# A change to a kernel

A Trainium2 kernel in Tile for eight cores. Each change is traced through the code before it is run; then its result is given, and at the end why.

## The inputs

From the reference program:

~~~python
kernel_name = 'mk_xattn_ffn_d1_seqx_r4_a4984a'
~~~

The reference program's inputs, by name, type and shape, before any split over the cores:

~~~text
x: bfloat16 [16, 128, 512]
ctx_2048: bfloat16 [16, 128, 512]
L0_xattn_Wq: bfloat16 [128, 128]
L0_xattn_bq: bfloat16 [128]
L0_xattn_Wk: bfloat16 [128, 128]
L0_xattn_bk: bfloat16 [128]
L0_xattn_Wv: bfloat16 [128, 128]
L0_xattn_bv: bfloat16 [128]
L0_xattn_Wo: bfloat16 [128, 128]
L0_xattn_bo: bfloat16 [128]
L0_ffn_gate_w: bfloat16 [32, 512]
L0_ffn_w_gate_proj: bfloat16 [32, 192, 512]
L0_ffn_w_up_proj: bfloat16 [32, 192, 512]
L0_ffn_w_down_proj: bfloat16 [32, 512, 192]
~~~

## The kernel

This version passes the check below.

~~~python
import contextlib
import itertools
import numpy as np
import ml_dtypes
import concourse.bass as bass
import concourse.tile as tile
from concourse import mybir
F32 = mybir.dt.float32
BF = mybir.dt.bfloat16
ALU = mybir.AluOpType
AF = mybir.ActivationFunctionType
GROUPS = [list(range(8))]
def input_shard_spec():
    ax = ("core_a", "core_b", "hbm")
    return {
        "x": (ax, None, None),
        "ctx_2048": (ax, None, None),
        "L0_ffn_w_gate_proj": (ax, None, None),
        "L0_ffn_w_up_proj": (ax, None, None),
        "L0_ffn_w_down_proj": (ax, None, None),
    }
CAP = 56
def _tables():
    inv = 1.0 / 10000.0 ** (np.arange(0, 16, 2, dtype=np.float32) / 16)
    f = np.arange(512, dtype=np.float32)[:, None] * inv[None, :]
    pos = np.concatenate([f, f], axis=-1)
    c = np.arange(128) % 16
    cs = np.concatenate([np.cos(pos)[:, c].T, np.sin(pos)[:, c].T], axis=1).astype(np.float32)
    P = np.zeros((128, 128), np.float32)
    for o in range(128):
        j = o % 16
        if j < 8:
            P[o, o + 8] = -1.0
        else:
            P[o, o - 8] = 1.0
    heads = np.repeat(np.eye(8, dtype=np.float32), 16, axis=0)
    tri = np.triu(np.ones((128, 128), np.float32), 1)
    cst = np.concatenate([np.eye(128, dtype=np.float32), P.T, tri, heads], axis=1)
    iota = np.repeat(np.arange(1, CAP + 1, dtype=np.float32), 32)[None, :]
    bf = ml_dtypes.bfloat16
    return cs.astype(bf), cst.astype(bf), iota.astype(bf)
def kernel(tc, ins, outs):
    nc = tc.nc
    out = outs[0]
    cs_np, cst_np, iota_np = _tables()
    cs_d = nc.inline_tensor(cs_np)
    cst_d = nc.inline_tensor(cst_np)
    iota_d = nc.inline_tensor(iota_np)
    with (
        tc.tile_pool(name="const", bufs=1) as cp,
        tc.tile_pool(name="work", bufs=2) as wp,
        tc.psum_pool(name="ps_av", bufs=1) as ps_av,
        tc.psum_pool(name="ps_ms", bufs=3) as ps_ms,
        contextlib.ExitStack() as stk,
    ):
        ps_sc = stk.enter_context(tc.psum_pool(name="ps_sc", bufs=2))
        def ms(shape, dt, nm):
            return ps_ms.tile(shape, dt, name=nm, tag="ms")
        x_sb = [cp.tile([128, 512], BF, name=f"x_sb{b}") for b in range(2)]
        c_sb = [cp.tile([128, 512], BF, name=f"c_sb{b}") for b in range(2)]
        cst = cp.tile([128, 392], BF, name="cst")
        cs = cp.tile([128, 1024], BF, name="cs")
        wnat = [cp.tile([128, 128], BF, name=f"wnat{n}") for n in range(4)]
        bias_bf = cp.tile([128, 4], BF, name="bias_bf")
        gw_nat = cp.tile([32, 512], BF, name="gw_nat")
        iota = cp.tile([128, CAP, 32], BF, name="iota")
        nat = cp.tile([128, 9216], BF, name="nat", tag="nat")
        wg_nat = nat[:, 0:3072].rearrange("p (a h) -> p a h", a=6)
        wu_nat = nat[:, 3072:6144].rearrange("p (a h) -> p a h", a=6)
        wd_nat = nat[:, 6144:9216].rearrange("p (k e i) -> p k e i", k=4, e=4)
        W = [ins["L0_xattn_" + k] for k in ("Wq", "Wk", "Wv", "Wo")]
        B_ = [ins["L0_xattn_" + k] for k in ("bq", "bk", "bv", "bo")]
        nc.sync.dma_start(x_sb[0][:], ins["x"][0])
        nc.scalar.dma_start(cst[:], cst_d[:, :])
        nc.gpsimd.dma_start(wnat[0][:], W[0][:, :])
        nc.sync.dma_start(c_sb[0][:], ins["ctx_2048"][0])
        nc.scalar.dma_start(wnat[1][:], W[1][:, :])
        nc.gpsimd.dma_start(bias_bf[:, 1:2], B_[1][:].unsqueeze(1))
        nc.gpsimd.dma_start(bias_bf[:, 0:1], B_[0][:].unsqueeze(1))
        nc.sync.dma_start(cs[:], cs_d[:, :])
        nc.scalar.dma_start(wnat[2][:], W[2][:, :])
        nc.sync.dma_start(x_sb[1][:], ins["x"][1])
        nc.sync.dma_start(c_sb[1][:], ins["ctx_2048"][1])
        nc.sync.dma_start(wnat[3][:], W[3][:, :])
        nc.sync.dma_start(bias_bf[:, 2:3], B_[2][:].unsqueeze(1))
        nc.sync.dma_start(bias_bf[:, 3:4], B_[3][:].unsqueeze(1))
        def load_experts(after):
            wgf = ins["L0_ffn_w_gate_proj"][:, :, :].rearrange("e i h -> (e i) h")
            wuf = ins["L0_ffn_w_up_proj"][:, :, :].rearrange("e i h -> (e i) h")
            ds = [
                nc.sync.dma_start(gw_nat[:], ins["L0_ffn_gate_w"][:, :]),
                nc.sync.dma_start(wg_nat, wgf.rearrange("(a p) h -> p a h", p=128)),
                nc.sync.dma_start(wu_nat, wuf.rearrange("(a p) h -> p a h", p=128)),
            ]
            for e in range(4):
                ds.append(nc.sync.dma_start(
                    wd_nat[:, :, e, :], ins["L0_ffn_w_down_proj"][e].rearrange("(k p) i -> p k i", p=128)
                ))
            ds.append(nc.sync.dma_start(
                iota[:].rearrange("p s e -> p (s e)"), iota_d[:, :].to_broadcast([128, CAP * 32])
            ))
            tc.add_manual_dep(
                ds[0].ins, after.ins.name,
                mybir.DependencyInfo(mybir.DependencyClass.Sync, mybir.DependencyReason.DATA),
                reason="expert weights after the attention inputs",
            )
            for d in ds[1:]:
                tc.add_manual_dep(
                    d.ins, ds[0].ins.name,
                    mybir.DependencyInfo(mybir.DependencyClass.NoSync, mybir.DependencyReason.DATA),
                    reason="order",
                )
        ident = cst[:, 0:128]
        mhalf = cp.tile([128, 1], F32, name="mhalf")
        nc.vector.memset(mhalf[:], -0.5)
        warm = cp.tile([128, 2], F32, name="warm")
        nc.vector.memset(warm[:], 1.0)
        nc.gpsimd.tensor_tensor(warm[:, 0:1], warm[:, 1:2], mhalf[:], op=ALU.pow)
        wz = cp.tile([128, 512], BF, name="wz")
        nc.vector.memset(wz[:], 0.0)
        wzp = ps_sc.tile([128, 2, 512], F32, name="wzp", tag="sc")
        def busy(n, dst=None):
            w = 512 if dst is None else 288
            for _ in range(n):
                nc.tensor.matmul(wzp[:, 0, :] if dst is None else dst[:, 0:w], wz[:, 0:128], wz[:, 0:w], start=True, stop=True)
        busy(7)
        warm2 = cp.tile([128, 1], F32, name="warm2")
        nc.scalar.activation(warm2[:], mhalf[:], AF.Exp)
        bias = cp.tile([128, 4], F32, name="bias")
        par = cp.tile([128, 8], F32, name="par")
        nc.vector.tensor_copy(par[:], cst[:, 384:392])
        E_ = mybir.EngineType
        def ln_stats(src):
            st = wp.tile([128, 6], F32, name="ln_st", tag="ln_st")
            mv = wp.tile([128, 2], F32, name="ln_mv", tag="ln_mv")
            ve = wp.tile([128, 1], F32, name="ln_ve", tag="ln_ve")
            rs = wp.tile([128, 1], F32, name="ln_rs", tag="ln_rs")
            nc.vector.bn_stats(st[:], src)
            nc.vector.bn_aggr(mv[:], st[:])
            nc.vector.tensor_scalar_add(ve[:], mv[:, 1:2], 1e-5)
            nc.gpsimd.tensor_tensor(rs[:], ve[:], mhalf[:], op=ALU.pow)
            return mv, rs
        def ln_apply(dst, src, mr):
            nc.vector.tensor_scalar(dst, src, mr[0][:, 0:1], mr[1][:], op0=ALU.subtract, op1=ALU.mult)
        qkT = [cp.tile([128, 256], BF, name=f"qkT{n}") for n in range(2)]
        voT = [cp.tile([128, 128], BF, name=f"voT{n}") for n in range(2)]
        brot = cp.tile([128, 2], F32, name="brot")
        xn = [cp.tile([128, 512], BF, name=f"xn{b}") for b in range(2)]
        gwT = cp.tile([128, 4, 32], BF, name="gwT")
        bov = cp.tile([128, 1], F32, name="bov")
        def evac(eng, dst, src):
            if eng == "a":
                nc.scalar.copy(dst, src)
            else:
                nc.vector.tensor_copy(dst, src)
        def prep_qk(n):
            wps = ms([128, 256], F32, "wps")
            nc.tensor.matmul(wps[:], wnat[n][:], cst[:, 0:256], start=True, stop=True)
            nc.scalar.copy(qkT[n][:], wps[:])
        def prep_vo(n, eng):
            wps = ms([128, 128], F32, "wps2")
            nc.tensor.matmul(wps[:], wnat[2 + n][:], ident, start=True, stop=True)
            evac(eng, voT[n][:], wps[:])
        def proj(wi, src):
            p0 = ms([128, 512], F32, "p0")
            nc.tensor.matmul(p0[:], qkT[wi][:, 0:128], src, start=True, stop=True)
            p1 = ms([128, 512], F32, "p1")
            nc.tensor.matmul(p1[:], qkT[wi][:, 128:256], src, start=True, stop=True)
            return p0, p1
        def bias_act(wi, ps):
            a0 = wp.tile([128, 512], BF, name="a0", tag="a0", bufs=1)
            a1 = wp.tile([128, 512], BF, name="a1", tag="a1", bufs=1)
            nc.scalar.activation(a0[:], ps[0][:], AF.Identity, bias=bias[:, wi : wi + 1])
            nc.scalar.activation(a1[:], ps[1][:], AF.Identity, bias=brot[:, wi : wi + 1])
            return a0, a1
        def rot_act(a, r):
            t0 = wp.tile([128, 512], BF, name="u0", tag="u0", bufs=1)
            t1 = wp.tile([128, 512], BF, name="u1", tag="u1", bufs=1)
            nc.vector.tensor_tensor(t0[:], a[0][:], cs[:, 0:512], op=ALU.mult)
            nc.vector.tensor_tensor(t1[:], a[1][:], cs[:, 512:1024], op=ALU.mult)
            nc.vector.tensor_add(r[:], t0[:], t1[:])
        def rot_dve(wi, ps, r):
            t0 = wp.tile([128, 512], F32, name="t0", tag="t0", bufs=1)
            t1 = wp.tile([128, 512], F32, name="t1", tag="t1", bufs=1)
            nc.vector.scalar_tensor_tensor(t0[:], ps[0][:], bias[:, wi : wi + 1], cs[:, 0:512], op0=ALU.add, op1=ALU.mult)
            last = nc.vector.scalar_tensor_tensor(t1[:], ps[1][:], brot[:, wi : wi + 1], cs[:, 512:1024], op0=ALU.add, op1=ALU.mult)
            nc.vector.tensor_add(r[:], t0[:], t1[:])
            return last
        def mask(qr, qm, h0, h1, eng=None):
            for h in range(h0, h1):
                (eng or nc.vector).tensor_scalar_mul(qm[:, h, :], qr[:], par[:, h : h + 1])
        def v_mm(b):
            vps = ms([128, 4, 128], F32, "vps")
            for st in range(4):
                nc.tensor.matmul(vps[:, st, :], c_sb[b][:, st * 128 : st * 128 + 128], voT[0][:], start=True, stop=True)
            return vps
        def v_evac(va, vps, eng):
            evac(eng, va[:, :, :, 0:16], vps[:].rearrange("p s (h c) -> p s h c", c=16))
        kr = [cp.tile([128, 512], BF, name=f"kr{b}") for b in range(2)]
        qr = cp.tile([128, 512], BF, name="qr")
        qm = [cp.tile([128, 8, 512], BF, name=f"qm{b}") for b in range(2)]
        va = [cp.tile([128, 4, 8, 17], BF, name=f"va{b}") for b in range(2)]
        on = [cp.tile([128, 4, 8, 16], BF, name=f"on{b}") for b in range(2)]
        keep = [0]
        def attention(b):
            steps = [(hp, st) for hp in range(4) for st in range(4)]
            scs = {}
            def scores(n):
                hp, st = steps[n]
                sc = ps_sc.tile([128, 2, 512], F32, name="sc", tag="sc")
                busy(keep[0], sc[:, 0, :])
                for j in range(2):
                    nc.tensor.matmul(
                        sc[:, j, :], kr[b][:, st * 128 : st * 128 + 128], qm[b][:, 2 * hp + j, :], start=True, stop=True
                    )
                scs[n] = sc
            scores(0)
            scores(1)
            av = None
            for n, (hp, st) in enumerate(steps):
                pt = wp.tile([128, 2, 512], BF, name="pt", tag="pt", bufs=3)
                nc.scalar.activation(pt[:], scs.pop(n)[:], AF.Exp, scale=0.25)
                yield
                if n + 2 < 16:
                    scores(n + 2)
                if st == 0:
                    av = ps_av.tile([128, 4, 2, 17], F32, name="av", tag="av")
                for j in range(2):
                    h = 2 * hp + j
                    for tt in range(4):
                        nc.tensor.matmul(
                            av[:, tt, j, :], pt[:, j, tt * 128 : tt * 128 + 128], va[b][:, st, h, :],
                            start=(st == 0 and j == 0 and tt == 0), stop=(st == 3 and j == 1 and tt == 3),
                            skip_group_check=True,
                        )
                yield
                if st == 3:
                    rd = wp.tile([128, 4, 2, 1], F32, name="rd", tag="rd")
                    nc.vector.reciprocal(rd[:], av[:, :, :, 16:17])
                    nc.vector.tensor_tensor(
                        on[b][:, :, 2 * hp : 2 * hp + 2, :], av[:, :, :, 0:16],
                        rd[:].to_broadcast([128, 4, 2, 16]), op=ALU.mult,
                    )
        x1 = [cp.tile([128, 512], F32, name=f"x1_{b}") for b in range(2)]
        x2 = [cp.tile([128, 512], BF, name=f"x2_{b}") for b in range(2)]
        S = [cp.tile([128, CAP, 32], BF, name=f"S{b}") for b in range(2)]
        WS = cp.tile([128, 64, 32], BF, name="WS")
        WST = [cp.tile([128, 16, 128], BF, name=f"WST{b}") for b in range(2)]
        wbs = [cp.tile([128, 32], BF, name=f"wb{b}") for b in range(2)]
        def post(b):
            otp = ms([128, 512], BF, "otp")
            for tt in range(4):
                nc.tensor.transpose(otp[:, tt * 128 : tt * 128 + 128], on[b][:, tt].rearrange("p h c -> p (h c)"), ident)
            oT = wp.tile([128, 512], BF, name="oT", tag="oT", bufs=1)
            nc.vector.tensor_copy(oT[:], otp[:])
            yield
            pp = ms([128, 512], F32, "pp")
            nc.tensor.matmul(pp[:], voT[1][:], oT[:], start=True, stop=True)
            nc.vector.scalar_tensor_tensor(x1[b][:], pp[:], bov[:], x_sb[b][:], op0=ALU.add, op1=ALU.add)
            mr = ln_stats(x1[b][:])
            yield
            yield
            ln_apply(x2[b][:], x1[b][:], mr)
            yield
            tps = ms([128, 4, 128], BF, "tps")
            for k in range(4):
                nc.tensor.transpose(tps[:, k, :], x2[b][:, k * 128 : k * 128 + 128], ident)
            x2T = wp.tile([128, 4, 128], BF, name="x2T", tag="x2T", bufs=1)
            nc.vector.tensor_copy(x2T[:], tps[:])
            yield
            lps = ms([128, 64], F32, "lps")
            for k in range(4):
                nc.tensor.matmul(lps[:, 0:32], x2T[:, k, :], gwT[:, k, :], start=k == 0, stop=k == 3)
            lg = wp.tile([128, 32], F32, name="lg", tag="lg")
            nc.vector.tensor_copy(lg[:], lps[:, 0:32])
            m8 = wp.tile([128, 8], F32, name="m8", tag="m8")
            nc.vector.max(m8[:], lg[:])
            lr = wp.tile([128, 32], F32, name="lr", tag="lr")
            nc.vector.match_replace(lr[:], m8[:], lg[:], -3.0e38)
            sel = wp.tile([128, 32], BF, name="sel", tag="sel")
            nc.vector.tensor_tensor(sel[:], lr[:], lg[:], op=ALU.not_equal)
            yield
            cps = ms([128, 64], F32, "cnt")
            nc.tensor.matmul(cps[:, 0:32], cst[:, 256:384], sel[:], start=True, stop=True)
            pos = wp.tile([128, 32], BF, name="pos", tag="pos")
            nc.vector.scalar_tensor_tensor(pos[:], cps[:, 0:32], 1.0, sel[:], op0=ALU.add, op1=ALU.mult)
            nc.vector.tensor_tensor(
                S[b][:], iota[:], pos[:].unsqueeze(1).to_broadcast([128, CAP, 32]), op=ALU.is_equal
            )
            yield
            nm = wp.tile([128, 1], F32, name="nm", tag="nm")
            nc.vector.tensor_scalar_mul(nm[:], m8[:, 0:1], -1.0)
            ex = wp.tile([128, 32], F32, name="ex", tag="ex")
            nc.scalar.activation(ex[:], lg[:], AF.Exp, bias=nm[:])
            wm = wp.tile([128, 32], F32, name="wm", tag="wm")
            ws = wp.tile([128, 1], F32, name="ws", tag="ws")
            nc.vector.scalar_tensor_tensor(wm[:], ex[:], 1.0, sel[:], op0=ALU.mult, op1=ALU.mult, accum_out=ws[:])
            wr = wp.tile([128, 1], F32, name="wr", tag="wr")
            nc.vector.reciprocal(wr[:], ws[:])
            nc.vector.tensor_scalar(wbs[b][:], wm[:], wr[:], 0.5, op0=ALU.mult, op1=ALU.mult)
            yield
        def weighted(b, engs):
            nc.vector.tensor_tensor(
                WS[:, 0:CAP, :], S[b][:], wbs[b][:].unsqueeze(1).to_broadcast([128, CAP, 32]), op=ALU.mult
            )
            yield
            for g in range(4):
                tp = ms([128, 4, 128], BF, "wst")
                for q in range(4):
                    c = g * 4 + q
                    for e in range(2):
                        nc.tensor.transpose(tp[e * 64 : e * 64 + 64, q, :], WS[:, :, 2 * c + e], ident)
                evac(engs[g % len(engs)], WST[b][:, g * 4 : g * 4 + 4, :], tp[:])
                yield
        xgr = [[cp.tile([128, 8, 8 * CAP], BF, name=f"xgr{b}{ep}") for ep in range(2)] for b in range(2)]
        yr = [cp.tile([128, 8, 512], BF, name=f"yr{ep}") for ep in range(2)]
        def gather_send(b, engs):
            with tc.collective(replica_groups=GROUPS, shared_outs=[t[:] for t in xgr[b]], sems=2) as cc:
                n = 0
                Sv = S[b][:].rearrange("p s (S a c) -> p a S c s", S=8, a=2)
                for ep in range(2):
                    xg = cp.tile([128, 8, 4, 2 * CAP], BF, name="xg", tag=f"xg{ep}")
                    for k in range(4):
                        for hf in range(2):
                            gp = ms([128, 4, 2 * CAP], F32, "gp")
                            nc.tensor.matmul(
                                gp[:], x2[b][:, k * 128 : k * 128 + 128], Sv[:, ep, hf * 4 : hf * 4 + 4],
                                start=True, stop=True,
                            )
                            evac(engs[n % len(engs)], xg[:, hf * 4 : hf * 4 + 4, k, :], gp[:])
                            n += 1
                            yield
                    inc = cc.remote_dma_broadcast_einops(
                        xgr[b][ep][:], xg[:].rearrange("p S k f -> p S (k f)"),
                        remote_sem=cc.sems[ep], rearrange="R P S F -> S P R F",
                    )
                    cc.wait_inc(cc.sems[ep], inc, acquire=[xgr[b][ep][:]])
        wgT = cp.tile([128, 4, 768], BF, name="wgT")
        wuT = cp.tile([128, 4, 768], BF, name="wuT")
        wdT = cp.tile([128, 4, 512], BF, name="wdT")
        wdH = cp.tile([128, 4, 512], BF, name="wdH")
        hts = [[cp.tile([128, 8, 64], BF, name=f"h{part}{v}") for part in range(3)] for v in range(2)]
        def prep_small():
            bp = ms([128, 8], F32, "bp2")
            nc.vector.tensor_copy(bias[:, 2:4], bias_bf[:, 2:4])
            nc.tensor.matmul(bp[:, 4:5], voT[1][:], bias_bf[:, 2:3], start=True, stop=True)
            nc.vector.tensor_add(bov[:], bp[:, 4:5], bias[:, 3:4])
            yield
            gps = ms([128, 4, 32], BF, "gps")
            for k in range(4):
                nc.tensor.transpose(gps[:, k, :], gw_nat[:, k * 128 : k * 128 + 128], ident[0:32, 0:32])
            nc.vector.tensor_copy(gwT[:], gps[:])
            yield
        def prep_experts():
            for src, dst in ((wg_nat, wgT), (wu_nat, wuT)):
                for k in range(4):
                    tp_ = ms([128, 768], BF, "tp_")
                    for a in range(6):
                        nc.tensor.transpose(tp_[:, a * 128 : a * 128 + 128], src[:, a, k * 128 : k * 128 + 128], ident)
                    nc.vector.tensor_copy(dst[:, k, :], tp_[:])
                    yield
            for e in range(4):
                tp_ = ms([128, 512], BF, "tpd")
                for k in range(4):
                    nc.tensor.transpose(tp_[:, k * 128 : k * 128 + 128], wd_nat[:, k, e, 0:128], ident)
                nc.vector.tensor_copy(wdT[:, e, :], tp_[:])
                yield
            for pr in range(2):
                tp_ = ms([128, 512], BF, "tpd")
                for k in range(4):
                    for e in range(2):
                        nc.tensor.transpose(
                            tp_[e * 64 : e * 64 + 64, k * 128 : k * 128 + 128],
                            wd_nat[:, k, 2 * pr + e, 128:192], ident,
                        )
                for e in range(2):
                    nc.vector.tensor_copy(wdH[e * 64 : e * 64 + 64, 2 * pr + e, :], tp_[e * 64 : e * 64 + 64, :])
                yield
        ps_f = [None]
        def ffn(b, pr, y, engs):
            hs = hts[pr]
            xv = xgr[b][pr][:].rearrange("p R (k e s) -> p k e R s", k=4, e=2)
            N = 8 * CAP
            for part in range(3):
                g_ = ps_f[0].tile([128, N], F32, name="g_", tag="f")[:]
                u_ = ps_f[0].tile([128, N], F32, name="u_", tag="f")[:]
                for dst, w_ in ((g_, wgT), (u_, wuT)):
                    for k in range(4):
                        if part < 2:
                            c0 = (2 * pr + part) * 192
                            nc.tensor.matmul(dst, w_[:, k, c0 : c0 + 128], xv[:, k, part], start=k == 0, stop=k == 3)
                        else:
                            for e in range(2):
                                c0 = (2 * pr + e) * 192 + 128
                                nc.tensor.matmul(
                                    dst[e * 64 : e * 64 + 64], w_[:, k, c0 : c0 + 64], xv[:, k, e],
                                    start=k == 0, stop=k == 3, skip_group_check=True,
                                )
                    if dst is g_:
                        th = wp.tile([128, N], BF, name="th", tag="th")
                        nc.scalar.activation(th[:], g_, AF.Tanh, scale=0.5)
                        t2 = wp.tile([128, N], BF, name="t2", tag="t2")
                        nc.vector.scalar_tensor_tensor(t2[:], th[:], 1.0, g_, op0=ALU.add, op1=ALU.mult)
                        yield
                nc.vector.tensor_tensor(
                    hs[part][:, :, 0:CAP], t2[:].rearrange("p (R s) -> p R s", R=8),
                    u_.rearrange("p (R s) -> p R s", R=8), op=ALU.mult,
                )
                yield
            for R in range(8):
                yp = ms([128, 512], F32, "yp")
                for e in range(2):
                    o = yp[e * 64 : e * 64 + 64, :]
                    nc.tensor.matmul(o, hs[e][:, R, :], wdT[:, 2 * pr + e, :], start=True, stop=False, skip_group_check=True)
                for e in range(2):
                    o = yp[e * 64 : e * 64 + 64, :]
                    nc.tensor.matmul(o, hs[2][:, R, :], wdH[:, 2 * pr + e, :], start=False, stop=True, skip_group_check=True)
                evac(engs[R % len(engs)], y[:, R, :], yp[:])
                yield
        def new_y(pr):
            return cp.tile([128, 8, 512], BF, name="y", tag=f"y{pr}")
        def send_y(cc, pr, y):
            inc = cc.remote_dma_broadcast_einops(
                yr[pr][:], y[:], remote_sem=cc.sems[pr], rearrange="R P S F -> S P R F"
            )
            cc.wait_inc(cc.sems[pr], inc, acquire=[yr[pr][:]])
        def y_block():
            return tc.collective(replica_groups=GROUPS, shared_outs=[t[:] for t in yr], sems=2)
        def combine(b):
            cb = ps_av.tile([128, 512], F32, name="cb", tag="av")
            for pr in range(2):
                for R in range(8):
                    nc.tensor.matmul(
                        cb[:], WST[b][:, R * 2 + pr, :], yr[pr][:, R, :],
                        start=pr == 0 and R == 0, stop=pr == 1 and R == 7,
                    )
                    if R % 2 == 1:
                        yield
            ob = cp.tile([128, 512], BF, name=f"ob{b}")
            nc.vector.tensor_add(ob[:], x1[b][:], cb[:])
            yield ob
        def send_out(b, ob):
            oall = cp.tile([128, 8, 512], BF, name="oall", tag="nat")
            with tc.collective(replica_groups=GROUPS, shared_outs=[oall[:]], sems=1) as cc:
                (s0,) = cc.sems
                n0 = cc.remote_dma_broadcast_einops(oall[:], ob[:], remote_sem=s0, repeat="R p n -> S p R n")
                cc.wait_inc(s0, n0, acquire=[oall[:]])
            ov = out.rearrange("(r b) p n -> b p r n", b=2)
            nc.sync.dma_start(ov[b], oall[:])
        def drain(g):
            r = None
            for r in g:
                pass
            return r
        def pull(g, n=1):
            for _ in range(n):
                if next(g, StopIteration) is StopIteration:
                    return False
            return True
        def rope1():
            mask(qr, qm[0], 4, 8)
            yield
            mr = ln_stats(x_sb[1][:])
            ps = proj(1, c_sb[1][:])
            yield
            ln_apply(xn[1][:], x_sb[1][:], mr)
            rot_dve(1, ps, kr[1])
            yield
            ps = proj(0, xn[1][:])
            yield
            rot_dve(0, ps, qr)
            yield
            mask(qr, qm[1], 0, 8, nc.gpsimd)
            vps = v_mm(1)
            yield
            v_evac(va[1], vps, "v")
            yield
        with tc.manual_schedule(engines={E_.PE, E_.DVE, E_.Activation}):
            nc.vector.memset(WS[:, CAP:64, :], 0.0)
            for e in range(4):
                o = 64 * (e % 2)
                nc.vector.memset(wdH[64 - o : 128 - o, e, :], 0.0)
            for ht in hts:
                for t in ht:
                    nc.vector.memset(t[:, :, CAP:64], 0.0)
            for b in range(2):
                nc.vector.memset(va[b][:, :, :, 16:17], 1.0)
            mr0 = ln_stats(x_sb[0][:])
            prep_qk(1)
            prep_qk(0)
            kps = proj(1, c_sb[0][:])
            bps = ms([128, 8], F32, "bps")
            nc.tensor.matmul(bps[:, 0:2], cst[:, 128:256], bias_bf[:, 0:2], start=True, stop=True)
            nc.vector.tensor_copy(bias[:, 0:2], bias_bf[:, 0:2])
            nc.vector.tensor_copy(brot[:], bps[:, 0:2])
            ln_apply(xn[0][:], x_sb[0][:], mr0)
            qps = proj(0, xn[0][:])
            load_experts(rot_dve(1, kps, kr[0]))
            qa = bias_act(0, qps)
            rot_act(qa, qr)
            mask(qr, qm[0], 0, 2)
            busy(4)
            prep_vo(0, "a")
            vps = v_mm(0)
            busy(4)
            v_evac(va[0], vps, "v")
            mask(qr, qm[0], 2, 4)
            prep_vo(1, "v")
            at = attention(0)
            f1, f2, f3 = rope1(), prep_small(), prep_experts()
            for i, _ in enumerate(at):
                if i >= 1 and i % 2 == 0:
                    if not pull(f1) and not pull(f2):
                        pull(f3)
                elif i >= 20:
                    pull(f3)
            drain(f1), drain(f2)
            at = attention(1)
            p0 = post(0)
            x0 = gather_send(0, "va")
            for i, _ in enumerate(at):
                if i % 2 == 0 and i >= 2 and pull(p0):
                    continue
                if i >= 18:
                    drain(x0)
                else:
                    pull(f3)
            drain(p0), drain(x0), drain(f3)
            stk.close()
            ps_f[0] = stk.enter_context(tc.psum_pool(name="ps_f", bufs=4))
            w0 = weighted(0, "av")
            p1 = post(1)
            pull(p1)
            y0 = [new_y(pr) for pr in range(2)]
            f = itertools.chain(ffn(0, 0, y0[0], "av"), ffn(0, 1, y0[1], "av"))
            while pull(p1):
                if not pull(w0):
                    pull(f)
            drain(w0)
            x1g = gather_send(1, "av")
            drain(x1g)
            w1 = weighted(1, "av")
            while pull(f, 2):
                pull(w1)
            drain(w1)
            with y_block() as cc:
                for pr in range(2):
                    send_y(cc, pr, y0[pr])
            y1 = [new_y(pr) for pr in range(2)]
            f = ffn(1, 0, y1[0], "av")
            c0 = combine(0)
            pull(f, 10)
            ob0 = None
            for r in c0:
                pull(f)
                if r is not None:
                    ob0 = r
            drain(f)
            send_out(0, ob0)
            with y_block() as cc:
                send_y(cc, 0, y1[0])
                drain(ffn(1, 1, y1[1], "av"))
                send_y(cc, 1, y1[1])
            ob1 = drain(combine(1))
        send_out(1, ob1)
~~~

## The check

Each version is built for the chip and then run in the instruction-level simulator with its race detector on. The run must end, and the outputs must be finite and agree with the reference within bounds. A version can fail by a data race, a semaphore race, a deadlock, NaN or inf, wrong values, a read of memory that it has not written, or a refusal by the build. The simulator fills memory that was never written with NaN and refuses most reads of bytes that still belong to an earlier tile. Tile gives a tile its slot at its first write; tiles of one tag take their slots in the order in which the code first writes them, while other ready work may be reordered; a deadlock over slots is found when the kernel is built.

## Change 1, to the kernel above

~~~diff
--- before.py
+++ after.py
@@ -201,14 +201,12 @@
         qm = [cp.tile([128, 8, 512], BF, name=f"qm{b}") for b in range(2)]
         va = [cp.tile([128, 4, 8, 17], BF, name=f"va{b}") for b in range(2)]
         on = [cp.tile([128, 4, 8, 16], BF, name=f"on{b}") for b in range(2)]
-        keep = [0]
-        def attention(b):
-            steps = [(hp, st) for hp in range(4) for st in range(4)]
+        def attention():
+            steps = [(b, hp, st) for b in range(2) for hp in range(4) for st in range(4)]
             scs = {}
             def scores(n):
-                hp, st = steps[n]
+                b, hp, st = steps[n]
                 sc = ps_sc.tile([128, 2, 512], F32, name="sc", tag="sc")
-                busy(keep[0], sc[:, 0, :])
                 for j in range(2):
                     nc.tensor.matmul(
                         sc[:, j, :], kr[b][:, st * 128 : st * 128 + 128], qm[b][:, 2 * hp + j, :], start=True, stop=True
@@ -217,11 +215,11 @@
             scores(0)
             scores(1)
             av = None
-            for n, (hp, st) in enumerate(steps):
+            for n, (b, hp, st) in enumerate(steps):
                 pt = wp.tile([128, 2, 512], BF, name="pt", tag="pt", bufs=3)
                 nc.scalar.activation(pt[:], scs.pop(n)[:], AF.Exp, scale=0.25)
                 yield
-                if n + 2 < 16:
+                if n + 2 < len(steps):
                     scores(n + 2)
                 if st == 0:
                     av = ps_av.tile([128, 4, 2, 17], F32, name="av", tag="av")
@@ -233,7 +231,6 @@
                             start=(st == 0 and j == 0 and tt == 0), stop=(st == 3 and j == 1 and tt == 3),
                             skip_group_check=True,
                         )
-                yield
                 if st == 3:
                     rd = wp.tile([128, 4, 2, 1], F32, name="rd", tag="rd")
                     nc.vector.reciprocal(rd[:], av[:, :, :, 16:17])
@@ -313,13 +310,13 @@
                 evac(engs[g % len(engs)], WST[b][:, g * 4 : g * 4 + 4, :], tp[:])
                 yield
         xgr = [[cp.tile([128, 8, 8 * CAP], BF, name=f"xgr{b}{ep}") for ep in range(2)] for b in range(2)]
-        yr = [cp.tile([128, 8, 512], BF, name=f"yr{ep}") for ep in range(2)]
+        yr = [cp.tile([128, 8, 512], BF, name=f"yr{ep}", tag=f"yr{ep}") for ep in range(2)]
         def gather_send(b, engs):
             with tc.collective(replica_groups=GROUPS, shared_outs=[t[:] for t in xgr[b]], sems=2) as cc:
                 n = 0
                 Sv = S[b][:].rearrange("p s (S a c) -> p a S c s", S=8, a=2)
                 for ep in range(2):
-                    xg = cp.tile([128, 8, 4, 2 * CAP], BF, name="xg", tag=f"xg{ep}")
+                    xg = cp.tile([128, 8, 4, 2 * CAP], BF, name="xg", tag=f"y{ep}")
                     for k in range(4):
                         for hf in range(2):
                             gp = ms([128, 4, 2 * CAP], F32, "gp")
@@ -377,14 +374,21 @@
                     nc.vector.tensor_copy(wdH[e * 64 : e * 64 + 64, 2 * pr + e, :], tp_[e * 64 : e * 64 + 64, :])
                 yield
         ps_f = [None]
-        def ffn(b, pr, y, engs):
+        def gu_tile(nm):
+            if ps_f[0] is None:
+                return ms([128, 8 * CAP], F32, nm)[:]
+            return ps_f[0].tile([128, 8 * CAP], F32, name=nm, tag="f")[:]
+        def gates(b, pr):
             hs = hts[pr]
             xv = xgr[b][pr][:].rearrange("p R (k e s) -> p k e R s", k=4, e=2)
             N = 8 * CAP
             for part in range(3):
-                g_ = ps_f[0].tile([128, N], F32, name="g_", tag="f")[:]
-                u_ = ps_f[0].tile([128, N], F32, name="u_", tag="f")[:]
-                for dst, w_ in ((g_, wgT), (u_, wuT)):
+                g_ = gu_tile("g_")
+                u_ = None
+                for w_ in (wgT, wuT):
+                    if w_ is wuT:
+                        u_ = gu_tile("u_")
+                    dst = u_ if w_ is wuT else g_
                     for k in range(4):
                         if part < 2:
                             c0 = (2 * pr + part) * 192
@@ -396,7 +400,7 @@
                                     dst[e * 64 : e * 64 + 64], w_[:, k, c0 : c0 + 64], xv[:, k, e],
                                     start=k == 0, stop=k == 3, skip_group_check=True,
                                 )
-                    if dst is g_:
+                    if w_ is wgT:
                         th = wp.tile([128, N], BF, name="th", tag="th")
                         nc.scalar.activation(th[:], g_, AF.Tanh, scale=0.5)
                         t2 = wp.tile([128, N], BF, name="t2", tag="t2")
@@ -407,46 +411,45 @@
                     u_.rearrange("p (R s) -> p R s", R=8), op=ALU.mult,
                 )
                 yield
+        def down(pr, y, engs, n0=0, n1=512):
+            hs = hts[pr]
             for R in range(8):
                 yp = ms([128, 512], F32, "yp")
                 for e in range(2):
-                    o = yp[e * 64 : e * 64 + 64, :]
-                    nc.tensor.matmul(o, hs[e][:, R, :], wdT[:, 2 * pr + e, :], start=True, stop=False, skip_group_check=True)
+                    o = yp[e * 64 : e * 64 + 64, n0:n1]
+                    nc.tensor.matmul(o, hs[e][:, R, :], wdT[:, 2 * pr + e, n0:n1], start=True, stop=False, skip_group_check=True)
                 for e in range(2):
-                    o = yp[e * 64 : e * 64 + 64, :]
-                    nc.tensor.matmul(o, hs[2][:, R, :], wdH[:, 2 * pr + e, :], start=False, stop=True, skip_group_check=True)
-                evac(engs[R % len(engs)], y[:, R, :], yp[:])
+                    o = yp[e * 64 : e * 64 + 64, n0:n1]
+                    nc.tensor.matmul(o, hs[2][:, R, :], wdH[:, 2 * pr + e, n0:n1], start=False, stop=True, skip_group_check=True)
+                evac(engs[R % len(engs)], y[:, R, :], yp[:, n0:n1])
                 yield
         def new_y(pr):
             return cp.tile([128, 8, 512], BF, name="y", tag=f"y{pr}")
-        def send_y(cc, pr, y):
-            inc = cc.remote_dma_broadcast_einops(
-                yr[pr][:], y[:], remote_sem=cc.sems[pr], rearrange="R P S F -> S P R F"
-            )
-            cc.wait_inc(cc.sems[pr], inc, acquire=[yr[pr][:]])
-        def y_block():
-            return tc.collective(replica_groups=GROUPS, shared_outs=[t[:] for t in yr], sems=2)
-        def combine(b):
-            cb = ps_av.tile([128, 512], F32, name="cb", tag="av")
-            for pr in range(2):
-                for R in range(8):
-                    nc.tensor.matmul(
-                        cb[:], WST[b][:, R * 2 + pr, :], yr[pr][:, R, :],
-                        start=pr == 0 and R == 0, stop=pr == 1 and R == 7,
-                    )
-                    if R % 2 == 1:
-                        yield
-            ob = cp.tile([128, 512], BF, name=f"ob{b}")
-            nc.vector.tensor_add(ob[:], x1[b][:], cb[:])
-            yield ob
-        def send_out(b, ob):
-            oall = cp.tile([128, 8, 512], BF, name="oall", tag="nat")
-            with tc.collective(replica_groups=GROUPS, shared_outs=[oall[:]], sems=1) as cc:
+        def send_y(sem, cc, dst, y):
+            inc = cc.remote_dma_broadcast_einops(dst[:], y[:], remote_sem=sem, rearrange="R P S F -> S P R F")
+            cc.wait_inc(sem, inc, acquire=[dst[:]])
+        def y_block(dsts):
+            return tc.collective(replica_groups=GROUPS, shared_outs=[t[:] for t in dsts], sems=len(dsts))
+        def comb(b, cb, pr, src, n0, n1, first, last):
+            for R in range(8):
+                nc.tensor.matmul(
+                    cb[:, n0:n1], WST[b][:, R * 2 + pr, :], src[:, R, :],
+                    start=first and R == 0, stop=last and R == 7,
+                )
+                if R % 2 == 1:
+                    yield
+        def out_cols(b, cb, n0, n1):
+            w = n1 - n0
+            ob = cp.tile([128, w], BF, name=f"ob{b}_{n0}")
+            nc.vector.tensor_add(ob[:], x1[b][:, n0:n1], cb[:, n0:n1])
+            o0 = 4096 * b + 8 * n0
+            oall = oall_all[:, o0 : o0 + 8 * w].rearrange("p (R n) -> p R n", R=8)
+            with tc.collective(replica_groups=GROUPS, shared_outs=[oall], sems=1) as cc:
                 (s0,) = cc.sems
-                n0 = cc.remote_dma_broadcast_einops(oall[:], ob[:], remote_sem=s0, repeat="R p n -> S p R n")
-                cc.wait_inc(s0, n0, acquire=[oall[:]])
+                i0 = cc.remote_dma_broadcast_einops(oall, ob[:], remote_sem=s0, repeat="R p n -> S p R n")
+                cc.wait_inc(s0, i0, acquire=[oall])
             ov = out.rearrange("(r b) p n -> b p r n", b=2)
-            nc.sync.dma_start(ov[b], oall[:])
+            nc.sync.dma_start(ov[b, :, :, n0:n1], oall)
         def drain(g):
             r = None
             for r in g:
@@ -506,60 +509,71 @@
             v_evac(va[0], vps, "v")
             mask(qr, qm[0], 2, 4)
             prep_vo(1, "v")
-            at = attention(0)
+            at = attention()
             f1, f2, f3 = rope1(), prep_small(), prep_experts()
-            for i, _ in enumerate(at):
-                if i >= 1 and i % 2 == 0:
-                    if not pull(f1) and not pull(f2):
-                        pull(f3)
-                elif i >= 20:
-                    pull(f3)
-            drain(f1), drain(f2)
-            at = attention(1)
             p0 = post(0)
             x0 = gather_send(0, "va")
-            for i, _ in enumerate(at):
-                if i % 2 == 0 and i >= 2 and pull(p0):
-                    continue
-                if i >= 18:
+            G = itertools.chain(gates(0, 0), gates(0, 1))
+            nf3 = 0
+            for n, _ in enumerate(at):
+                if n < 16:
+                    if n >= 1 and not pull(f1) and not pull(f2):
+                        pull(f3)
+                    if n >= 9:
+                        pull(f3)
+                elif n < 26:
+                    if not pull(p0):
+                        pull(f3)
+                else:
+                    drain(p0)
+                    drain(f3)
                     drain(x0)
-                else:
-                    pull(f3)
-            drain(p0), drain(x0), drain(f3)
+                    if n > 26:
+                        pull(G)
             stk.close()
             ps_f[0] = stk.enter_context(tc.psum_pool(name="ps_f", bufs=4))
+            oall_all = cp.tile([128, 8192], BF, name="oall_all", tag="nat")
+            y0 = [new_y(pr) for pr in range(2)]
+            D0, D1 = down(0, y0[0], "av"), down(1, y0[1], "av")
             w0 = weighted(0, "av")
+            F = itertools.chain(G, D0, D1)
             p1 = post(1)
-            pull(p1)
-            y0 = [new_y(pr) for pr in range(2)]
-            f = itertools.chain(ffn(0, 0, y0[0], "av"), ffn(0, 1, y0[1], "av"))
             while pull(p1):
-                if not pull(w0):
-                    pull(f)
+                pull(F)
+            x1g = gather_send(1, "av")
+            while pull(x1g, 2):
+                pull(F)
+            w1 = weighted(1, "av")
             drain(w0)
-            x1g = gather_send(1, "av")
-            drain(x1g)
-            w1 = weighted(1, "av")
-            while pull(f, 2):
+            while pull(F, 2):
                 pull(w1)
             drain(w1)
-            with y_block() as cc:
+            with y_block(yr) as cc:
                 for pr in range(2):
-                    send_y(cc, pr, y0[pr])
-            y1 = [new_y(pr) for pr in range(2)]
-            f = ffn(1, 0, y1[0], "av")
-            c0 = combine(0)
-            pull(f, 10)
-            ob0 = None
-            for r in c0:
-                pull(f)
-                if r is not None:
-                    ob0 = r
-            drain(f)
-            send_out(0, ob0)
-            with y_block() as cc:
-                send_y(cc, 0, y1[0])
-                drain(ffn(1, 1, y1[1], "av"))
-                send_y(cc, 1, y1[1])
-            ob1 = drain(combine(1))
-        send_out(1, ob1)
+                    send_y(cc.sems[pr], cc, yr[pr], y0[pr])
+            drain(gates(1, 0))
+            g = gates(1, 1)
+            pull(g, 2)
+            ya = new_y(0)
+            D = down(0, ya, "av")
+            cb0 = ps_av.tile([128, 512], F32, name="cb", tag="av")
+            c0 = itertools.chain(comb(0, cb0, 0, yr[0], 0, 512, True, False), comb(0, cb0, 1, yr[1], 0, 512, False, True))
+            drain(D)
+            drain(c0)
+            out_cols(0, cb0, 0, 512)
+            yb_ = cp.tile([128, 2, 8, 256], BF, name="yb", tag="y1")
+            yrb_ = cp.tile([128, 2, 8, 256], BF, name="yrb", tag="yr1")
+            yb = [yb_[:, i] for i in range(2)]
+            yrb = [yrb_[:, i] for i in range(2)]
+            cb1 = ps_av.tile([128, 512], F32, name="cb", tag="av")
+            with y_block([yr[0]] + yrb) as cc:
+                send_y(cc.sems[0], cc, yr[0], ya)
+                drain(g)
+                for i in range(2):
+                    drain(down(1, yb[i], "av", 256 * i, 256 * i + 256))
+                    send_y(cc.sems[1 + i], cc, yrb[i], yb[i])
+            for i in range(2):
+                n0, n1 = 256 * i, 256 * i + 256
+                drain(comb(1, cb1, 0, yr[0][:, :, n0:n1], n0, n1, True, False))
+                drain(comb(1, cb1, 1, yrb[i], n0, n1, False, True))
+                out_cols(1, cb1, n0, n1)
~~~

### Trace

1. Hunks in order.
 - `attention()` becomes one 32-step generator over both batches. `keep` and one of two yields per step go. Touches `sc`, `pt`, `av`.
 - `yr` gets explicit tags `yr0`/`yr1`. `xg` moves from tags `xg0`/`xg1` to `y0`/`y1`.
 - `ffn` splits into `gates` and `down`. `gu_tile` draws from tag `ms` until `ps_f` exists, then from tag `f`.
 - `send_y`, `y_block`, `comb` and `out_cols` are re-cut. `oall_all` [128, 8192] takes tag `nat`.
 - The driver is rewritten: attention, post, gather, gates and down interleave differently. `yb`/`yrb` take tags `y1`/`yr1`.

2. Merged attention. Is `kr[1]`/`qm[1]` written before its first use? `scores(16)` is traced when step 14 resumes after its yield. `rope1` yields seven times and is pulled at n = 1 to 7, so `kr[1]`, `qm[1]` and `va[1]` are all written by n = 7. `f2` runs at n = 8 and 9, so `bov` and `gwT` precede `post(0)`. `post(0)` starts at n = 16, after step 15 has resumed and written the last quarter of `on[0]`. The order stands.

3. `gates` through `ms`. At n = 26 the loop drains `p0`, `f3` and `x0`, so `wgT`, `wuT` and `S[0]` precede the gates. `if n > 26: pull(G)` fires for n = 27, 28, 29, 30, 31: five pulls.
 - One part of `gates` yields once after `t2` and once after the product, so `gates` has 6 yields and `G` has 12.
 - The fifth pull stops after part 2's `t2`. There `g_` has had its last read and `u_` has no tile yet, because `u_ = gu_tile("u_")` is called only in the second trip.
 - Can `u_` come from `ps_f` while `g_` came from `ms`? Yes, harmlessly: each is a whole [128, 448] fp32 tile, 1792 bytes in one bank.
 - Banks: 1 (`av`) + 3 (`ms`) + 4 (`sc`) = 8 before `stk.close()`, and 1 + 3 + 4 = 8 after. All `sc` reads are traced before the close.

4. Output tiles. `o0 = 4096 * b + 8 * n0` gives column ranges 0–4096, 4096–6144 and 6144–8192, disjoint and ending at the tile's edge. Tag `nat` holds 9216 columns, so 8192 fit. `nat` is last read by `prep_experts`, drained at n = 26. `ov[b, :, :, n0:n1]` matches [128, 8, w]. `i0` no longer collides with the column name `n0`.

5. Shared slots `y0` and `y1`. The pool is `tc.tile_pool(name="const", bufs=1)`, and neither `xg` nor `new_y` passes `bufs`, so each tag has exactly one slot. The tiles of tag `y0` are: `xg` of batch 0 (ep 0), `y0[0]`, `xg` of batch 1 (ep 0), `ya`. Sizes are 7168 bytes for `xg` and 8192 for `y`, so the slot is large enough. The question is whether their lives overlap.

6. Life of the first tile. `drain(x0)` at n = 26 writes both batch-0 `xg` tiles and sends them. Their last reader is the broadcast, traced there, so `y0[0]` may take the slot once that send is done. No trouble yet.

7. When is `y0[0]` first written? `F = itertools.chain(G, D0, D1)`, and `G` has 12 − 5 = 7 yields left. `post` yields after `oT`, after `ln_stats`, once more, after `ln_apply`, after `x2T`, after `sel`, after `S`, and after `wbs`: 8. So `while pull(p1): pull(F)` runs its body 8 times. Bodies 1 to 7 use up `G`. Body 8 enters `D0` with R = 0, whose `evac(engs[R % len(engs)], y[:, R, :], yp[:, n0:n1])` writes `y0[0][:, 0, :]` on ScalarE. That is the first write of `y0[0]`, and it takes slot `y0`.

8. What follows? `x1g = gather_send(1, "av")`, then `while pull(x1g, 2): pull(F)`. The first pull allocates `xg` with tag `y0` and its evacuation, n = 0, is also `"a"`, on ScalarE. Its slot still belongs to `y0[0]`.
 - `y0[0]` has seven more evacuations, R = 1 to 7, traced after this one, and its last reader is `send_y(cc.sems[pr], cc, yr[pr], y0[pr])`, after `drain(w1)`.
 - Therefore `xg`'s first write must wait for `y0[0]` to be released, while the release waits for evacuations and a send traced later.

9. Can reordering break the cycle? The driver is inside `tc.manual_schedule(engines={E_.PE, E_.DVE, E_.Activation})`, which names ScalarE, and the two evacuations sit on that queue. The Trainium skill's ScalarE queue is strict FIFO, so the ScalarE evacuations of `D0` at R = 2, 4, 6 cannot pass the blocked one once emitted in this order. Independently of that, tiles of one tag are first written in code order: `y0[0]` first, `xg` of batch 1 second.
 - Data closes the ring too: `y0[0]` is sent only by the block traced after `gather_send(1)` is exhausted and after `w1`.
 - Would a count off by one rescue it? If `D0` began one pull later, `xg` would hold `y0` after two evacuations and `D0`'s first evacuation would come between them and the remaining six. `xg` could then not finish before it. The interleaving `pull(x1g, 2)` / `pull(F)` is cyclic either way.

10. Remaining places. `ya` on `y0` and `yb_` on `y1` come after the `y0` sends. `yrb_` on `yr1` comes after `drain(c0)` traces the last read of `yr[1]`. `cb1` follows `out_cols(0, ...)`, which reads `cb0`. In `comb` for batch 1, start on columns 256–512 clears bank bits, but columns 0–256 have already finished, and the Trainium skill says bits rather than data are cleared. Those close.

11. Weighing. The one fault found is the single slot `y0`: a half-written `y0[0]` holds it when `xg` of batch 1 must take it, and neither can advance. The yield counts fix this on every schedule, so it comes before any run-time question. The expected result is a slot deadlock, reported while the kernel is built.

Verdict before the run: it deadlocks (chance of passing: 4 in 100).

### Result

The version deadlocked.

~~~text
concourse.bass_interp.DeadlockException: Deadlock detected!
Tile xg_1192 (needed by I-1195, InstTensorCopy from kernel.py::153) is waiting for a slot of tag 'y0' of pool 'const' (bufs=1); all of that tag's slots are held by y_1065.
Tile gp_1205 (needed by I-1206, InstMatmult from kernel.py::323) is waiting for a slot of tag 'ms' of pool 'ps_ms' (bufs=3); all of that tag's slots are held by gp_1193, gp_1196, yp_1199.
If the tiles on a line above must be live at the same time, raise bufs= for their tag or give some of them another tag.
Core 0, ins I-1204, InstTensorCopy from kernel.py::155 deadlocked waiting for instruction I-1198, InstTensorCopy from kernel.py::155 to start in instruction I-1204
Core 0, ins I-1207, InstTensorCopy from kernel.py::153 deadlocked waiting for instruction I-1206, InstMatmult from kernel.py::323 to complete in instruction I-1207
Core 0, ins I-1207, InstTensorCopy from kernel.py::153 deadlocked waiting for instruction I-1195, InstTensorCopy from kernel.py::153 to start in instruction I-1207
Core 0, ins I-1209, InstMatmult from kernel.py::323 deadlocked waiting for instruction I-1206, InstMatmult from kernel.py::323 to start in instruction I-1209
Core 0, ins I-1210, InstTensorCopy from kernel.py::155 deadlocked waiting for instruction I-1209, InstMatmult from kernel.py::323 to complete in instruction I-1210
Core 0, ins I-1210, InstTensorCopy from kernel.py::155 deadlocked waiting for instruction I-1204, InstTensorCopy from kernel.py::155 to start in instruction I-1210
Core 0, ins I-1210, InstTensorCopy from kernel.py::155 deadlocked waiting for instruction I-1206, InstMatmult from kernel.py::323 to start in instruction I-1210
Core 0, ins I-1212, InstMatmult from kernel.py::420 deadlocked waiting for instruction I-1209, InstMatmult from kernel.py::323 to start in instruction I-1212
Core 0, ins I-1213, InstMatmult from kernel.py::420 deadlocked waiting for instruction I-1212, InstMatmult from kernel.py::420 to start in instruction I-1213
[cut]
~~~

## Trying a fix

Steps 7 to 9 found this fault: `xg_1192`, batch 1's first send tile, waits for the one slot of tag `y0`, held by the unfinished `y_1065`. The line retagging `xg` is the fault; interleaved lives need separate slots, for `xg0` and `xg1` alike.

~~~diff
--- before.py
+++ after.py
@@ -317,5 +317,5 @@
                 Sv = S[b][:].rearrange("p s (S a c) -> p a S c s", S=8, a=2)
                 for ep in range(2):
-                    xg = cp.tile([128, 8, 4, 2 * CAP], BF, name="xg", tag=f"y{ep}")
+                    xg = cp.tile([128, 8, 4, 2 * CAP], BF, name="xg", tag=f"xg{ep}")
                     for k in range(4):
                         for hf in range(2):
~~~

Each `xg` then waits only for batch 0's send, and the `gp`/`yp` rotation can advance. The tags add 14336 bytes per partition, about 211808 in all against roughly 212992 usable, the same total as the passing kernel, since `oall_all` fits in `nat`. The remaining risk is a fault that the deadlock hid: `shared_outs` over slices of `oall_all` and `yrb_`, three semaphores in one block, or reuse of `yr1`. Passing is likelier than not. Chance of passing: 77 in 100.

The patched version passed the check.

The run confirms that separate `xg` slots suffice for the check; the patched version was not run on a chip. The patch cures the fault and keeps the interleaving, giving up only the shared slots. Batch 0's `xg` waits for no send, contrary to "Each". The `xg1` half was not tested alone: `D1` first writes `y0[1]` after all eight copies into the second `xg`, so only its send remains. That "`xg0` and `xg1` alike" need separate slots is therefore not shown: the message names tag `y0` alone.

## Why change 1 failed

The deciding rule is one slot per tag in pool `const` (`bufs=1`), with first writes in code order, on engines whose instructions `tc.manual_schedule` keeps in code order. The slot's holder `y0[0]` still needs evacuations that stand behind the copies waiting for the slot. The rule comes from the kernel's code, the stated check and the message's waits for an earlier instruction to start. Before the change `xg` had tags of its own, and `drain(x1g)` also traced the whole batch-1 gather before the first write of `y0[0]`, so the order alone already ruled out this cycle.

On a chip. The build stops while the instructions are being ordered, so no program exists and nothing reaches a chip.

The trace in hindsight. Steps 7 to 9 decided it, and their counts hold: 12 yields in `G`, 5 pulls, 7 left, 8 yields in `post`. Step 9's sentence that data closes the ring too is false: nothing of the batch-1 gather goes into `y0[0]`, and that its send is traced later is a matter of code order. The ring closes through the order on the engines. Step 9 followed ScalarE only; the message also shows the VectorE side, I-1204 behind I-1198, likely the R = 1 evacuation behind the second copy into `xg`. Step 8 did not mention that `ms` fills as a consequence. The result settles that the cycle is found while building. The pass of the patched version, with only the `xg` tags changed, also settles the doubts of steps 3, 4 and 10 as far as the check goes.

To carry over. When a change makes two tiles share a tag in a pool with `bufs=1` and also interleaves the generators that write them, count the yields to see whether one tile's first write falls between the other's first write and its last read. If it does, the later tile has to wait, and that is a deadlock only when a write or read that the holder still needs stands behind the waiting write. With more slots, ask the same of all the tiles that hold them.
